# A change to a kernel

A Trainium2 kernel in Tile for eight cores. Each change is traced through the code before it is run; then its result is given, and at the end why.

## The inputs

From the reference program:

~~~python
kernel_name = 'mk_perceiver_d1_seqx_r8_d2a0ea'
~~~

The reference program's inputs, by name, type and shape, before any split over the cores:

~~~text
x: bfloat16 [128, 32, 128]
ctx_768: bfloat16 [128, 257, 96]
L0_xattn_Wq: bfloat16 [128, 1024]
L0_xattn_Wk: bfloat16 [96, 1024]
L0_xattn_Wv: bfloat16 [96, 1024]
L0_xattn_Wo: bfloat16 [1024, 128]
L0_xattn_bo: bfloat16 [128]
L0_attn_mix_k: bfloat16 [1, 1, 128]
L0_attn_mix_v: bfloat16 [1, 1, 128]
L0_attn_mix_r: bfloat16 [1, 1, 128]
L0_attn_W_key: bfloat16 [128, 128]
L0_attn_W_value: bfloat16 [128, 128]
L0_attn_W_receptance: bfloat16 [128, 128]
L0_attn_W_output: bfloat16 [128, 128]
L0_attn_time_decay: bfloat16 [16]
L0_attn_time_first: bfloat16 [16]
L0_ffn_Wr: bfloat16 [8, 128]
L0_ffn_br: bfloat16 [8]
L0_ffn_W1: bfloat16 [8, 512, 128]
L0_ffn_b1: bfloat16 [8, 512]
L0_ffn_W2: bfloat16 [8, 128, 512]
L0_ffn_b2: bfloat16 [8, 128]
~~~

## The kernel

This version passes the check below.

~~~python
from concourse import mybir
from concourse.masks import make_identity
dt = mybir.dt
F = mybir.ActivationFunctionType
A = mybir.AluOpType
AX = mybir.AxisListType
BF, FP = dt.bfloat16, dt.float32
G = 2
NB = 8
SLOW = False
def input_shard_spec():
    ax = ("core_a", "core_b", "hbm")
    return {"x": (ax, None, None), "ctx_768": (ax, None, None)}
class K:
    pass
def load(tc, nc, ins, cp):
    k = K()
    V, S, T, P, D = nc.vector, nc.scalar, nc.tensor, nc.gpsimd, nc.sync
    def c(shape, d, name):
        return cp.tile(shape, d, name=name)
    k.c = c
    k.x = c([128, G, 2, 128], BF, "x_in")
    S.dma_start(out=k.x[:].rearrange("p a i c -> p a (i c)"),
                in_=ins["x"][:, :, :].flatten().rearrange("(a p ic) -> p a ic", a=G, p=128))
    k.wkT = c([128, 8, 96], BF, "wkT")
    k.wqT = c([128, 8, 128], BF, "wqT")
    k.wvT = c([128, 8, 96], BF, "wvT")
    D.dma_start_transpose(k.wkT[:], ins["L0_xattn_Wk"][:, :])
    D.dma_start_transpose(k.wqT[:], ins["L0_xattn_Wq"][:, :])
    k.ctx = c([128, 16, 2, 96], BF, "ctx_nat")
    k.clb = c([128, 16, 96], BF, "clb")
    S.dma_start(out=k.clb[:], in_=ins["ctx_768"][:, 256, :].partition_broadcast(128))
    for lo, hi in ((0, 4), (4, 16)):
        S.dma_start(out=k.ctx[:, lo:hi].rearrange("p b j e -> p b (j e)"),
                    in_=ins["ctx_768"][lo:hi, 0:256, :].rearrange("b (p j) e -> p b (j e)", j=2))
    S.preload_act_table_set("natural_log_exp_and_others")
    k.wo = c([128, 8, 128], BF, "wo")
    P.dma_start(out=k.wo[:], in_=ins["L0_xattn_Wo"][:, :].rearrange("(j p) c -> p j c", p=128))
    k.bo_b = c([128, 128], BF, "bo_b")
    P.dma_start(out=k.bo_b[:], in_=ins["L0_xattn_bo"][:].partition_broadcast(128))
    k.rwn = c([128, 4, 128], BF, "rwn")
    for n, w in enumerate(("W_key", "W_value", "W_receptance", "W_output")):
        P.dma_start(out=k.rwn[:, n, :], in_=ins["L0_attn_" + w][:, :])
    k.sm = c([48, 128], BF, "sm")
    for n, w in enumerate(("mix_k", "mix_v", "mix_r")):
        P.dma_start(out=k.sm[n:n + 1, :], in_=ins["L0_attn_" + w][0, :, :])
    P.dma_start(out=k.sm[3:35, :], in_=ins["L0_ffn_b1"][:, :].rearrange("e (c f) -> (e c) f", f=128))
    k.td = c([1, 2, 16], BF, "td")
    P.dma_start(out=k.td[:, 0, :], in_=ins["L0_attn_time_decay"][:].unsqueeze(0))
    P.dma_start(out=k.td[:, 1, :], in_=ins["L0_attn_time_first"][:].unsqueeze(0))
    k.wr = c([8, 129], BF, "wr")
    P.dma_start(out=k.wr[:, 0:128], in_=ins["L0_ffn_Wr"][:, :])
    P.dma_start(out=k.wr[:, 128:129], in_=ins["L0_ffn_br"][:].unsqueeze(1))
    k.b2 = c([8, 128], BF, "b2")
    P.dma_start(out=k.b2[:], in_=ins["L0_ffn_b2"][:, :])
    k.w1n = c([128, 32, 128], BF, "w1n")
    for q in range(4):
        D.dma_start(out=k.w1n[:, 8 * q:8 * q + 8, :],
                    in_=ins["L0_ffn_W1"][2 * q:2 * q + 2, :, :].rearrange("e (c f) d -> f (e c) d", f=128))
    return k
def setup(nc, k, ps):
    c = k.c
    V, S, T, P, D = nc.vector, nc.scalar, nc.tensor, nc.gpsimd, nc.sync
    wz = c([128, 512], BF, "wz")
    V.memset(wz[:], 0.0)
    warm = ps.tile([128, 512], FP, name="warm", tag="S", bufs=2)
    for _ in range(12):
        T.matmul(warm[:], lhsT=wz[:, 0:128], rhs=wz[:], start=True, stop=True)
    k.ident = c([128, 128], BF, "ident")
    make_identity(nc, k.ident[:])
    k.identf = c([128, 128], FP, "identf")
    P.tensor_copy(k.identf[:], k.ident[:])
    k.eps = c([128, 1], FP, "eps")
    V.memset(k.eps[:], 1e-5)
    k.ctxA = c([128, 16, 2, 128], BF, "ctxA")
    V.memset(k.ctxA[:, :, :, 96:128], 0.0)
    V.memset(k.ctxA[:, :, :, 96:97], 1.0)
    k.ctxT = c([128, 16, 2, 128], BF, "ctxT")
    k.M = c([128, 16, 128], BF, "M")
    V.memset(k.M[:, :, 96:128], 0.0)
    k.os = [c([128, 2, 4, 128], BF, f"os{n}") for n in range(3)]
    k.VO = c([128, 16, 128], BF, "VO")
    k.xn3 = [c([128, 2, 128], FP, f"xn3_{g}") for g in range(G)]
    k.x2T = [c([128, NB, 33], BF, f"x2T{g}") for g in range(G)]
    k.ekp = [c([128, NB, 33], FP, f"ekp{g}") for g in range(G)]
    k.ebp = [c([128, NB, 33], FP, f"ebp{g}") for g in range(G)]
def ctx_prep(nc, k, lo, hi):
    nc.gpsimd.tensor_tensor(k.ctxA[:, lo:hi, :, 0:96], k.ctx[:, lo:hi],
                            k.clb[:, lo:hi].unsqueeze(2).to_broadcast([128, hi - lo, 2, 96]), A.subtract)
    nc.sync.dma_start_transpose(k.ctxT[:, lo:hi].rearrange("e b j p -> e (b j) p"),
                                k.ctxA[:, lo:hi].rearrange("p b j e -> p (b j e)"))
def fold_q(nc, k, ps):
    for j in range(4):
        pm = ps.tile([128, 4, 96], FP, name="pm", tag="psO", bufs=2)
        for q in range(4):
            h = 2 * (4 * (j // 2) + q) + j % 2
            r0 = 64 * (h % 2)
            nc.tensor.matmul(pm[:, q, :], lhsT=k.wqT[r0:r0 + 64, h // 2, :], rhs=k.wkT[r0:r0 + 64, h // 2, :],
                             start=True, stop=True)
        dst = k.M[:, :, 0:96].rearrange("p (a q t) e -> p a t q e", a=2, t=2)[:, j // 2, j % 2]
        if j % 2:
            nc.scalar.activation(dst, pm[:], F.Copy, scale=0.125)
        else:
            nc.vector.tensor_scalar(dst, pm[:], 0.125, None, A.mult)
def fold_v(nc, k, ins, ps):
    nc.gpsimd.memset(k.VO[96:128], 0.0)
    nc.sync.dma_start_transpose(k.wvT[:], ins["L0_xattn_Wv"][:, :])
    for j in range(4):
        pm = ps.tile([96, 4, 128], FP, name="pvo", tag="mm", bufs=2)
        for q in range(4):
            h = 2 * (4 * (j // 2) + q) + j % 2
            r0 = 64 * (h % 2)
            nc.tensor.matmul(pm[:, q, :], lhsT=k.wvT[r0:r0 + 64, h // 2, :], rhs=k.wo[r0:r0 + 64, h // 2, :],
                             start=True, stop=True)
        dst = k.VO[0:96].rearrange("p (a q t) e -> p a t q e", a=2, t=2)[:, j // 2, j % 2]
        if j % 2:
            nc.scalar.activation(dst, pm[:], F.Copy)
        else:
            nc.vector.tensor_copy(dst, pm[:])
def os_pads(nc, k):
    for t in k.os:
        nc.gpsimd.memset(t[:, :, :, 96:128], 0.0)
def prep_rwkv(nc, k, ps):
    c = k.c
    V, S, T, P, D = nc.vector, nc.scalar, nc.tensor, nc.gpsimd, nc.sync
    k.xbo = c([128, G, 2, 128], FP, "xbo")
    P.tensor_tensor(k.xbo[:].rearrange("p a i c -> p (a i) c"), k.x[:].rearrange("p a i c -> p (a i) c"),
                    k.bo_b[:].unsqueeze(1).to_broadcast([128, 2 * G, 128]), A.add)
    rwT = c([128, 4, 128], BF, "rwT")
    D.dma_start_transpose(rwT[:], k.rwn[:].rearrange("o n c -> o (n c)"))
    k.woT = rwT[:, 3, :]
    smT = ps.tile([128, 48], BF, name="smT", tag="mm", bufs=2)
    T.transpose(smT[:, 0:35], k.sm[0:35, :], k.ident[0:35, 0:35])
    cols = c([128, 35], FP, "cols")
    V.tensor_copy(cols[:], smT[:, 0:35])
    k.b1c = cols[:, 3:35]
    om = c([128, 3], FP, "om")
    V.tensor_scalar(om[:], cols[:, 0:3], -1.0, 1.0, A.mult, A.add)
    k.wA = c([128, 3, 128], BF, "wA")
    k.wB = c([128, 3, 128], BF, "wB")
    for n in range(3):
        V.tensor_scalar(k.wA[:, n, :], rwT[:, n, :], cols[:, n:n + 1], None, A.mult)
        V.tensor_scalar(k.wB[:, n, :], rwT[:, n, :], om[:, n:n + 1], None, A.mult)
    tdr = c([1, 2, 16, 8], BF, "tdr")
    V.tensor_copy(tdr[:], k.td[:].unsqueeze(3).to_broadcast([1, 2, 16, 8]))
    one = c([1, 1], BF, "one")
    V.memset(one[:], 1.0)
    ptd = ps.tile([128, 2], FP, name="ptd", tag="mm", bufs=2)
    for n in range(2):
        T.matmul(ptd[:, n:n + 1], lhsT=tdr[:, n, :, :].rearrange("o h e -> o (h e)"), rhs=one[:],
                 start=True, stop=True)
    eu = c([128, 4], FP, "eu")
    S.activation(eu[:, 0:2], ptd[:], F.Exp)
    S.activation(eu[:, 2:3], eu[:, 0:1], F.Exp, scale=-1.0)
    k.wc = c([128, 3], FP, "wc")
    V.tensor_scalar(k.wc[:, 0:1], eu[:, 2:3], 1e-7, None, A.max)
    V.tensor_tensor(k.wc[:, 1:2], k.wc[:, 0:1], eu[:, 1:2], A.mult)
    V.tensor_scalar(k.wc[:, 2:3], k.wc[:, 0:1], 1e-6, None, A.mult)
    tio = c([128, 33], FP, "tio")
    P.iota(tio[:], [[1, 33]], base=0, channel_multiplier=0, allow_small_or_imprecise_dtypes=True)
    dec = c([128, 33], FP, "dec")
    V.tensor_scalar(dec[:], tio[:], eu[:, 0:1], 87.3, A.mult, A.is_le)
    V.tensor_scalar(dec[:], dec[:], k.wc[:, 0:1], None, A.mult)
    V.memset(dec[:, 0:1], 0.0)
    V.memset(dec[:, 32:33], 0.0)
    k.dec = c([128, NB, 33], FP, "dec8")
    P.tensor_copy(k.dec[:], dec[:].unsqueeze(1).to_broadcast([128, NB, 33]))
    k.blk = c([128, 128], BF, "blk")
    P.memset(k.blk[:], 1.0)
    bv = k.blk[:].rearrange("p (h e) -> p h e", e=8)
    P.affine_select(out=bv, in_=bv, pattern=[[-8, 16], [0, 8]], compare_op=A.is_ge, fill=0.0, base=0,
                    channel_multiplier=1)
    P.affine_select(out=bv, in_=bv, pattern=[[8, 16], [0, 8]], compare_op=A.is_ge, fill=0.0, base=7,
                    channel_multiplier=-1)
    for g in range(G):
        for t in (k.x2T[g], k.ekp[g], k.ebp[g]):
            P.memset(t[:, :, 0:1], 0.0)
def prep_ffn(nc, k, ins, ps):
    c = k.c
    V, S, T, P, D = nc.vector, nc.scalar, nc.tensor, nc.gpsimd, nc.sync
    k.w1T = c([128, 32, 128], BF, "w1T")
    k.w2T = c([128, 4, 1024], BF, "w2T")
    for q in range(4):
        D.dma_start_transpose(k.w2T[:, :, 256 * q:256 * q + 256],
                              ins["L0_ffn_W2"][2 * q:2 * q + 2, :, :].rearrange("e d f -> (e d) f"))
    w1m = c([128, 32, 128], BF, "w1m")
    for q in range(4):
        sl = slice(8 * q, 8 * q + 8)
        P.tensor_tensor(w1m[:, sl, 1:128], k.w1n[:, sl, 1:128],
                        k.w1n[:, sl, 0:1].to_broadcast([128, 8, 127]), A.subtract)
        P.tensor_copy(w1m[:, sl, 0], k.b1c[:, sl])
        D.dma_start_transpose(k.w1T[:, sl, :], w1m[:, sl, :].rearrange("f n d -> f (n d)"))
    wrm = c([8, 128], FP, "wrm")
    V.tensor_tensor(wrm[:], k.wr[:, 0:128], k.wr[:, 0:1].to_broadcast([8, 128]), A.subtract)
    V.tensor_copy(wrm[:, 0:1], k.wr[:, 128:129])
    pw = ps.tile([128, 8], FP, name="pw", tag="mm", bufs=2)
    T.transpose(pw[:], wrm[:], k.identf[0:8, 0:8])
    k.wrT = c([128, 8], FP, "wrT")
    V.tensor_copy(k.wrT[:], pw[:])
    k.rank = c([128, 8], FP, "rk")
    P.iota(k.rank[:], [[-1, 8]], base=8, channel_multiplier=0, allow_small_or_imprecise_dtypes=True)
    for g in range(G):
        P.memset(k.xn3[g][:, :, 0:1], 1.0)
def layernorm(nc, k, wp, src, dst, n, c0=0):
    V, S = nc.vector, nc.scalar
    st = wp.tile([128, n, 6], FP, name="st")
    mv = wp.tile([128, n, 2], FP, name="mv")
    for i in range(n):
        V.bn_stats(st[:, i, :], src[:, i, :])
        V.bn_aggr(mv[:, i, :], st[:, i, :])
    rs = wp.tile([128, n, 2], FP, name="rs")
    S.activation(rs[:, :, 0], mv[:, :, 1], F.Ln, bias=k.eps[:])
    S.activation(rs[:, :, 1], rs[:, :, 0], F.Exp, scale=-0.5)
    for i in range(n):
        V.tensor_scalar(dst[:, i, c0:], src[:, i, c0:], mv[:, i, 0:1], rs[:, i, 1:2], A.subtract, A.mult)
def qproj(nc, k, g, wp, ps):
    V, S, T, P = nc.vector, nc.scalar, nc.tensor, nc.gpsimd
    xn = wp.tile([128, 2, 128], BF, name="xn")
    layernorm(nc, k, wp, k.x[:, g], xn, 2)
    pt = ps.tile([128, 2, 128], BF, name="pt", tag="mm", bufs=2)
    for i in range(2):
        T.transpose(pt[:, i, :], xn[:, i, :], k.ident[:])
    xnT = wp.tile([128, 256], BF, name="xnT")
    V.tensor_copy(xnT[:], pt[:].rearrange("p i n -> p (i n)"))
    if g == 0:
        fold_q(nc, k, ps)
    q = wp.tile([128, 16, 2, 128], BF, name="q")
    for h2 in range(8):
        pq = ps.tile([128, 2, 256], FP, name="pq", tag="psO", bufs=2)
        for u in range(2):
            T.matmul(pq[:, u, :], lhsT=k.M[:, 2 * h2 + u, :], rhs=xnT[:], start=True, stop=True)
        dst = q[:, 2 * h2:2 * h2 + 2].rearrange("e h i p -> e h (i p)")
        if h2 % 2 == 0:
            S.activation(dst, pq[:], F.Copy)
        else:
            V.tensor_copy(dst, pq[:])
    return q
def attn(nc, k, g, wp, ps, slow, flags, q, hooks):
    V, S, T, P = nc.vector, nc.scalar, nc.tensor, nc.gpsimd
    OT = wp.tile([128, NB, 512], BF, name="OT")
    for bl in range(NB):
        b = g * NB + bl
        if bl in hooks:
            hooks[bl]()
        cs = slice(16 * bl, 16 * bl + 16)
        sT = ps.tile([128, 2, 512], FP, name="sT", tag="S", bufs=2)
        if slow:
            nm = wp.tile([128, 4], FP, name="nm")
            nmb = wp.tile([128, 4], BF, name="nmb")
            qb = wp.tile([128, 16, 2, 16], BF, name="qb")
            V.tensor_copy(qb[:], q[:, :, :, cs])
            qf = qb[:].rearrange("e h i p -> e (h i p)")
            for t in range(4):
                sn = ps.tile([128, 256], FP, name="sn", tag="mm", bufs=2)
                T.matmul(sn[:], lhsT=qf[:, 128 * t:128 * t + 128],
                         rhs=k.ctxT[:, b].rearrange("e j p -> e (j p)"), start=True, stop=True)
                V.tensor_reduce(nm[:, t:t + 1], sn[:], AX.X, A.max)
            V.tensor_scalar(nmb[:], nm[:], 0.0, -1.0, A.max, A.mult)
        for j in range(2):
            T.matmul(sT[:, j, :], lhsT=k.ctxT[:, b, j, :], rhs=q[:, :, :, cs], start=True, stop=not slow)
            if slow:
                for t in range(4):
                    T.matmul(sT[:, j, 128 * t:128 * t + 128], lhsT=nmb[:, t:t + 1].to_broadcast([128, 128]),
                             rhs=k.ident[:], start=False, stop=(t == 3))
        pT = wp.tile([128, 2, 512], BF, name="pT")
        if slow:
            S.activation(pT[:], sT[:], F.Exp)
        else:
            S.activation(pT[:], sT[:], F.Exp, accum_out=flags[:, b:b + 1])
        o = ps.tile([128, 4, 97], FP, name="o", tag="psO", bufs=2)
        for t in range(4):
            for j in range(2):
                T.matmul(o[:, t, :], lhsT=pT[:, j, 128 * t:128 * t + 128], rhs=k.ctxA[:, b, j, 0:97],
                         start=(t == 0 and j == 0), stop=(j == 1), skip_group_check=True)
        r = wp.tile([128, 4], FP, name="r")
        if slow:
            last = wp.tile([128, 4], FP, name="last")
            S.activation(last[:], nmb[:], F.Exp)
            V.tensor_tensor(r[:], o[:, :, 96], last[:], A.add)
        else:
            V.tensor_scalar(r[:], o[:, :, 96], 1.0, None, A.add)
        V.reciprocal(r[:], r[:])
        os = k.os[(b // 2) % 3]
        for t in range(4):
            V.scalar_tensor_tensor(os[:, bl % 2, t, 0:96], o[:, t, 0:96], r[:, t:t + 1], k.clb[:, b, :],
                                   A.mult, A.add)
        if bl % 2:
            nc.sync.dma_start_transpose(OT[:, bl - 1:bl + 1, :].rearrange("e b (t n) -> e (b t) n", t=4),
                                        os[:].rearrange("n b t e -> n (b t e)"))
    yT = ps.tile([128, 2, 128], FP, name="yT", tag="mm", bufs=2)
    OTv = OT[:].rearrange("e b (h i p) -> e h i b p", h=16, i=2)
    for h in range(16):
        T.matmul(yT[:].rearrange("c i (b p) -> c i b p", b=NB), lhsT=k.VO[:, h, :], rhs=OTv[:, h],
                 start=(h == 0), stop=(h == 15))
    yS = wp.tile([128, 2, 128], FP, name="yS")
    S.activation(yS[:], yT[:], F.Copy)
    y = ps.tile([128, 2, 128], FP, name="y", tag="mm", bufs=2)
    for i in range(2):
        T.transpose(y[:, i, :], yS[:, i, :], k.identf[:])
    x1 = wp.tile([128, 2, 128], FP, name="x1")
    V.tensor_tensor(x1[:], y[:], k.xbo[:, g], A.add)
    return x1
def rwkv(nc, k, g, wp, ps, x1):
    V, S, T, P = nc.vector, nc.scalar, nc.tensor, nc.gpsimd
    xn = wp.tile([128, 2, 128], BF, name="xn2")
    layernorm(nc, k, wp, x1, xn, 2)
    pt = ps.tile([128, 2, 128], BF, name="pt2", tag="mm", bufs=2)
    for i in range(2):
        T.transpose(pt[:, i, :], xn[:, i, :], k.ident[:])
    x2T, ekp, ebp = k.x2T[g], k.ekp[g], k.ebp[g]
    for i in range(2):
        V.tensor_copy(x2T[:, :, 1:33].rearrange("c b (p i) -> c b p i", i=2)[:, :, :, i],
                      pt[:, i, :].rearrange("c (b p) -> c b p", p=16))
    cur, prev = x2T[:, :, 1:33], x2T[:, :, 0:32]
    kv = ps.tile([128, 2, 256], FP, name="kv", tag="psO", bufs=2)
    pr = ps.tile([128, 256], FP, name="pr", tag="mm", bufs=2)
    for n, o in ((0, kv[:, 0, :]), (1, kv[:, 1, :]), (2, pr[:])):
        T.matmul(o, lhsT=k.wA[:, n, :], rhs=cur, start=True, stop=False)
        T.matmul(o, lhsT=k.wB[:, n, :], rhs=prev, start=False, stop=True)
    ek = wp.tile([128, 256], BF, name="ek")
    S.activation(ek[:], kv[:, 0, :], F.Exp)
    eb = ps.tile([128, 256], FP, name="eb", tag="mm", bufs=2)
    T.matmul(eb[:], lhsT=k.blk[:], rhs=ek[:], start=True, stop=True)
    V.tensor_tensor(ekp[:, :, 1:33], kv[:, 1, :].rearrange("c (b t) -> c b t", b=NB),
                    ek[:].rearrange("c (b t) -> c b t", b=NB), A.mult)
    S.activation(ebp[:, :, 1:33], eb[:].rearrange("c (b t) -> c b t", b=NB), F.Copy)
    rc = wp.tile([128, 256], FP, name="rc")
    V.tensor_scalar(rc[:], pr[:], -43.0, None, A.max)
    S.activation(rc[:], rc[:], F.Exp, scale=-1.0)
    S.activation(rc[:], rc[:], F.Ln, bias=1.0)
    S.activation(rc[:], rc[:], F.Exp, scale=-1.0)
    za = wp.tile([128, NB, 33], FP, name="za")
    zb = wp.tile([128, NB, 33], FP, name="zb")
    fl = lambda t: t[:].rearrange("c b t -> c (b t)")
    V.tensor_tensor_scan(fl(zb), fl(ebp), fl(k.dec), 0.0, A.add, A.mult)
    V.tensor_tensor_scan(fl(za), fl(ekp), fl(k.dec), 0.0, A.add, A.mult)
    v3 = lambda t: t[:].rearrange("c (b t) -> c b t", b=NB)
    den = wp.tile([128, 256], FP, name="den")
    num = wp.tile([128, 256], FP, name="num")
    V.scalar_tensor_tensor(v3(den), ebp[:, :, 1:33], k.wc[:, 1:2], zb[:, :, 0:32], A.mult, A.add)
    V.tensor_scalar(den[:], den[:], k.wc[:, 2:3], 2.0 ** -20, A.max, A.mult)
    S.activation(den[:], den[:], F.Ln)
    S.activation(den[:], den[:], F.Exp, scale=-1.0)
    V.scalar_tensor_tensor(v3(num), ekp[:, :, 1:33], k.wc[:, 1:2], za[:, :, 0:32], A.mult, A.add)
    V.scalar_tensor_tensor(num[:], num[:], 2.0 ** -20, rc[:], A.mult, A.mult)
    rw = wp.tile([128, 2, 128], BF, name="rw")
    V.tensor_tensor(rw[:], num[:].rearrange("c (q i) -> c i q", i=2), den[:].rearrange("c (q i) -> c i q", i=2),
                    A.mult)
    po = ps.tile([128, 2, 128], FP, name="po2", tag="mm", bufs=2)
    for i in range(2):
        T.matmul(po[:, i, :], lhsT=rw[:, i, :], rhs=k.woT, start=True, stop=True)
    x2 = wp.tile([128, 2, 128], FP, name="x2")
    V.tensor_tensor(x2[:], po[:], x1[:], A.add)
    return x2
def ffn(nc, k, g, wp, ps, x2, outb):
    V, S, T, P = nc.vector, nc.scalar, nc.tensor, nc.gpsimd
    xn = k.xn3[g]
    layernorm(nc, k, wp, x2, xn, 2, c0=1)
    pt = ps.tile([128, 2, 128], FP, name="pt3", tag="mm", bufs=2)
    for i in range(2):
        T.transpose(pt[:, i, :], xn[:, i, :], k.identf[:])
    xb = wp.tile([128, 256], BF, name="xb")
    V.tensor_copy(xb[:], pt[:].rearrange("p i n -> p (i n)"))
    xf = wp.tile([128, 2, 128], FP, name="xf")
    S.activation(xf[:], pt[:], F.Copy)
    pl = ps.tile([128, 2, 8], FP, name="plg", tag="mm", bufs=2)
    for i in range(2):
        T.matmul(pl[:, i, :], lhsT=xf[:, i, :], rhs=k.wrT[:], start=True, stop=True)
    mx = wp.tile([128, 2], FP, name="mx")
    lg = wp.tile([128, 2, 8], FP, name="lg")
    V.tensor_reduce(mx[:], pl[:], AX.X, A.max)
    V.tensor_tensor(lg[:], pl[:], mx[:].unsqueeze(2).to_broadcast([128, 2, 8]), A.is_equal)
    V.tensor_tensor(lg[:], lg[:], k.rank[:].unsqueeze(1).to_broadcast([128, 2, 8]), A.mult)
    mx2 = wp.tile([128, 2], FP, name="mx2")
    V.tensor_reduce(mx2[:], lg[:], AX.X, A.max)
    oh = wp.tile([128, 2, 8], FP, name="oh")
    ohb = wp.tile([128, 2, 8], BF, name="ohb")
    V.tensor_tensor(oh[:], lg[:], mx2[:].unsqueeze(2).to_broadcast([128, 2, 8]), A.is_equal)
    V.tensor_copy(ohb[:], oh[:])
    poh = ps.tile([8, 256], BF, name="poh", tag="mm", bufs=2)
    for i in range(2):
        T.transpose(poh[:, 128 * i:128 * i + 128], ohb[:, i, :], k.ident[:])
    ohT = wp.tile([8, 256], BF, name="ohT")
    V.tensor_copy(ohT[:], poh[:])
    pb = ps.tile([128, 2, 128], FP, name="pb", tag="mm", bufs=2)
    for i in range(2):
        T.matmul(pb[:, i, :], lhsT=ohT[:, 128 * i:128 * i + 128], rhs=k.b2[:], start=True, stop=True)
    acc = wp.tile([128, 2, 128], FP, name="acc")
    V.tensor_tensor(acc[:], pb[:], x2[:], A.add)
    for e in range(8):
        hp = ps.tile([128, 4, 256], FP, name="hp", tag="S", bufs=2)
        hs = wp.tile([128, 4, 256], BF, name="hs")
        for q in range(4):
            T.matmul(hp[:, q, :], lhsT=k.w1T[:, 4 * e + q, :], rhs=xb[:], start=True, stop=True)
        if e in (1, 4, 6):
            V.tensor_scalar(hs[:], hp[:], 0.0, None, A.max)
        else:
            S.activation(hs[:], hp[:], F.Relu)
        y = ps.tile([128, 2, 128], FP, name="yf", tag="psO", bufs=2)
        for i in range(2):
            for q in range(4):
                T.matmul(y[:, i, :], lhsT=hs[:, q, 128 * i:128 * i + 128], rhs=k.w2T[:, q, 128 * e:128 * e + 128],
                         start=(q == 0), stop=(q == 3))
        for i in range(2):
            V.scalar_tensor_tensor(outb[:, g, i, :] if e == 7 else acc[:, i, :], y[:, i, :], oh[:, i, e:e + 1],
                                   acc[:, i, :], A.mult, A.add)
def kernel(tc, ins, outs):
    nc = tc.nc
    out = outs[0]
    with tc.sbuf_pool(name="cst", bufs=1) as cp, tc.sbuf_pool(name="wrk", bufs=2) as wp, \
            tc.psum_pool(name="ps", bufs=1) as ps:
        outb = cp.tile([128, G, 2, 128], BF, name="outb")
        every = [cp.tile([128, 8, 256], BF, name=f"every{g}") for g in range(G)]
        flags = cp.tile([128, 16], FP, name="flags")
        k = load(tc, nc, ins, cp)
        setup(nc, k, ps)
        ctx_prep(nc, k, 0, 2)
        q0 = qproj(nc, k, 0, wp, ps)
        ctx_prep(nc, k, 2, 4)
        os_pads(nc, k)
        def h0():
            ctx_prep(nc, k, 4, 8)
        def h2():
            ctx_prep(nc, k, 8, 12)
            fold_v(nc, k, ins, ps)
        def h4():
            prep_rwkv(nc, k, ps)
            ctx_prep(nc, k, 12, 16)
        x1 = [None] * G
        x2 = [None] * G
        x1[0] = attn(nc, k, 0, wp, ps, SLOW, flags, q0, {0: h0, 2: h2, 4: h4})
        q1 = qproj(nc, k, 1, wp, ps)
        x2[0] = rwkv(nc, k, 0, wp, ps, x1[0])
        x1[1] = attn(nc, k, 1, wp, ps, SLOW, flags, q1, {0: lambda: prep_ffn(nc, k, ins, ps)})
        x2[1] = rwkv(nc, k, 1, wp, ps, x1[1])
        for g in range(G):
            ffn(nc, k, g, wp, ps, x2[g], outb)
        with tc.collective(replica_groups=[list(range(8))], shared_outs=[e[:] for e in every], sems=G) as cc:
            for g in range(G):
                cc.remote_dma_broadcast_einops(every[g][:], outb[:, g].rearrange("p i c -> p (i c)"),
                                               remote_sem=cc.sems[g], repeat="R p f -> S p R f")
            for g in range(G):
                cc.wait_inc(cc.sems[g], 16, acquire=[every[g][:]])
        of = out[:, :, :].flatten().rearrange("(r a p ic) -> a p r ic", r=8, a=G, p=128)
        for g in range(G):
            nc.sync.dma_start(out=of[g], in_=every[g][:])
~~~

## The check

Each version is built for the chip and then run in the instruction-level simulator with its race detector on. The run must end, and the outputs must be finite and agree with the reference within bounds. A version can fail by a data race, a semaphore race, a deadlock, NaN or inf, wrong values, a read of memory that it has not written, or a refusal by the build. The simulator fills memory that was never written with NaN and refuses most reads of bytes that still belong to an earlier tile. Tile gives a tile its slot at its first write; tiles of one tag take their slots in the order in which the code first writes them, while other ready work may be reordered; a deadlock over slots is found when the kernel is built.

## Change 1, to the kernel above

~~~diff
--- before.py
+++ after.py
@@ -7,6 +7,7 @@
 BF, FP = dt.bfloat16, dt.float32
 G = 2
 NB = 8
+RAW = 4
 SLOW = False
 def input_shard_spec():
     ax = ("core_a", "core_b", "hbm")
@@ -20,51 +21,63 @@
         return cp.tile(shape, d, name=name)
     k.c = c
     k.x = c([128, G, 2, 128], BF, "x_in")
-    S.dma_start(out=k.x[:].rearrange("p a i c -> p a (i c)"),
-                in_=ins["x"][:, :, :].flatten().rearrange("(a p ic) -> p a ic", a=G, p=128))
     k.wkT = c([128, 8, 96], BF, "wkT")
     k.wqT = c([128, 8, 128], BF, "wqT")
     k.wvT = c([128, 8, 96], BF, "wvT")
+    k.ctxA = c([128, 16, 2, 128], BF, "ctxA")
+    k.ctx = c([128, 16, 2, 96], BF, "ctx")
     D.dma_start_transpose(k.wkT[:], ins["L0_xattn_Wk"][:, :])
+    S.dma_start(out=k.x[:].rearrange("p a i c -> p a (i c)"),
+                in_=ins["x"][:, :, :].flatten().rearrange("(a p ic) -> p a ic", a=G, p=128))
     D.dma_start_transpose(k.wqT[:], ins["L0_xattn_Wq"][:, :])
-    k.ctx = c([128, 16, 2, 96], BF, "ctx_nat")
+    def ctx_load(eng, lo, hi):
+        eng.dma_start(out=k.ctx[:, lo:hi].rearrange("p b j e -> p b (j e)"),
+                      in_=ins["ctx_768"][lo:hi, 0:256, :].rearrange("b (p j) e -> p b (j e)", j=2))
+    k.cl = c([16, 96], BF, "cl")
+    S.dma_start(out=k.cl[:], in_=ins["ctx_768"][:, 256, :])
+    for j in range(2):
+        S.dma_start(out=k.ctxA[:, 0:RAW, j, 0:96],
+                    in_=ins["ctx_768"][0:RAW, 0:256, :].rearrange("b (p j) e -> p b j e", j=2)[:, :, j])
+    k.clr = c([1, 16, 97], BF, "clr")
+    S.dma_start(out=k.clr[:, :, 0:96], in_=ins["ctx_768"][:, 256, :].unsqueeze(0))
     k.clb = c([128, 16, 96], BF, "clb")
-    S.dma_start(out=k.clb[:], in_=ins["ctx_768"][:, 256, :].partition_broadcast(128))
-    for lo, hi in ((0, 4), (4, 16)):
-        S.dma_start(out=k.ctx[:, lo:hi].rearrange("p b j e -> p b (j e)"),
-                    in_=ins["ctx_768"][lo:hi, 0:256, :].rearrange("b (p j) e -> p b (j e)", j=2))
+    S.dma_start(out=k.clb[:, RAW:], in_=ins["ctx_768"][RAW:, 256, :].partition_broadcast(128))
+    ctx_load(S, RAW, 8)
+    ctx_load(D, 8, 16)
     S.preload_act_table_set("natural_log_exp_and_others")
     k.wo = c([128, 8, 128], BF, "wo")
+    k.bo_b = c([128, 128], BF, "bo_b")
+    k.rwn = c([128, 4, 128], BF, "rwn")
+    k.sm = c([48, 128], BF, "sm")
+    k.td = c([1, 2, 16], BF, "td")
+    k.wr = c([8, 129], BF, "wr")
+    k.b2 = c([8, 128], BF, "b2")
+    k.w1n = c([128, 32, 128], BF, "w1n")
+    return k
+def load_rest(nc, k, ins):
+    P = nc.gpsimd
     P.dma_start(out=k.wo[:], in_=ins["L0_xattn_Wo"][:, :].rearrange("(j p) c -> p j c", p=128))
-    k.bo_b = c([128, 128], BF, "bo_b")
     P.dma_start(out=k.bo_b[:], in_=ins["L0_xattn_bo"][:].partition_broadcast(128))
-    k.rwn = c([128, 4, 128], BF, "rwn")
     for n, w in enumerate(("W_key", "W_value", "W_receptance", "W_output")):
         P.dma_start(out=k.rwn[:, n, :], in_=ins["L0_attn_" + w][:, :])
-    k.sm = c([48, 128], BF, "sm")
     for n, w in enumerate(("mix_k", "mix_v", "mix_r")):
         P.dma_start(out=k.sm[n:n + 1, :], in_=ins["L0_attn_" + w][0, :, :])
     P.dma_start(out=k.sm[3:35, :], in_=ins["L0_ffn_b1"][:, :].rearrange("e (c f) -> (e c) f", f=128))
-    k.td = c([1, 2, 16], BF, "td")
     P.dma_start(out=k.td[:, 0, :], in_=ins["L0_attn_time_decay"][:].unsqueeze(0))
     P.dma_start(out=k.td[:, 1, :], in_=ins["L0_attn_time_first"][:].unsqueeze(0))
-    k.wr = c([8, 129], BF, "wr")
+    for q in range(4):
+        P.dma_start(out=k.w1n[:, 8 * q:8 * q + 8, :],
+                    in_=ins["L0_ffn_W1"][2 * q:2 * q + 2, :, :].rearrange("e (c f) d -> f (e c) d", f=128))
     P.dma_start(out=k.wr[:, 0:128], in_=ins["L0_ffn_Wr"][:, :])
     P.dma_start(out=k.wr[:, 128:129], in_=ins["L0_ffn_br"][:].unsqueeze(1))
-    k.b2 = c([8, 128], BF, "b2")
     P.dma_start(out=k.b2[:], in_=ins["L0_ffn_b2"][:, :])
-    k.w1n = c([128, 32, 128], BF, "w1n")
-    for q in range(4):
-        D.dma_start(out=k.w1n[:, 8 * q:8 * q + 8, :],
-                    in_=ins["L0_ffn_W1"][2 * q:2 * q + 2, :, :].rearrange("e (c f) d -> f (e c) d", f=128))
-    return k
 def setup(nc, k, ps):
     c = k.c
     V, S, T, P, D = nc.vector, nc.scalar, nc.tensor, nc.gpsimd, nc.sync
     wz = c([128, 512], BF, "wz")
     V.memset(wz[:], 0.0)
     warm = ps.tile([128, 512], FP, name="warm", tag="S", bufs=2)
-    for _ in range(12):
+    for _ in range(16):
         T.matmul(warm[:], lhsT=wz[:, 0:128], rhs=wz[:], start=True, stop=True)
     k.ident = c([128, 128], BF, "ident")
     make_identity(nc, k.ident[:])
@@ -72,9 +85,11 @@
     P.tensor_copy(k.identf[:], k.ident[:])
     k.eps = c([128, 1], FP, "eps")
     V.memset(k.eps[:], 1e-5)
-    k.ctxA = c([128, 16, 2, 128], BF, "ctxA")
-    V.memset(k.ctxA[:, :, :, 96:128], 0.0)
-    V.memset(k.ctxA[:, :, :, 96:97], 1.0)
+    P.memset(k.ctxA[:, :, :, 97:128], 0.0)
+    P.memset(k.ctxA[:, :, :, 96:97], 1.0)
+    V.memset(k.clr[:, :, 96:97], 1.0)
+    k.ones = c([1, 128], BF, "ones")
+    V.memset(k.ones[:], 1.0)
     k.ctxT = c([128, 16, 2, 128], BF, "ctxT")
     k.M = c([128, 16, 128], BF, "M")
     V.memset(k.M[:, :, 96:128], 0.0)
@@ -84,6 +99,23 @@
     k.x2T = [c([128, NB, 33], BF, f"x2T{g}") for g in range(G)]
     k.ekp = [c([128, NB, 33], FP, f"ekp{g}") for g in range(G)]
     k.ebp = [c([128, NB, 33], FP, f"ebp{g}") for g in range(G)]
+def cl_prep(nc, k, ps):
+    k.clT = k.c([128, 16], FP, "clT")
+    k.clZ = k.c([128, 16], BF, "clZ")
+    nc.vector.memset(k.clT[:], 0.0)
+    nc.vector.memset(k.clZ[:], 0.0)
+    pc = ps.tile([96, 16], BF, name="pc", tag="mm", bufs=2)
+    nc.tensor.transpose(pc[:], k.cl[:], k.ident[0:16, 0:16])
+    nc.vector.tensor_copy(k.clT[0:96, :], pc[:])
+    nc.vector.tensor_copy(k.clZ[0:96, RAW:], pc[:, RAW:])
+def ctx_raw(nc, k, ps, lo, hi):
+    for lo in range(lo, hi, 2):
+        pt = ps.tile([128, 2, 2, 128], BF, name="pct", tag="mm", bufs=2)
+        for b in range(2):
+            for j in range(2):
+                nc.tensor.transpose(pt[:, b, j, :], k.ctxA[:, lo + b, j, :], k.ident[:])
+        for b in range(2):
+            nc.vector.tensor_scalar(k.ctxT[:, lo + b], pt[:, b], k.clT[:, lo + b:lo + b + 1], None, A.subtract)
 def ctx_prep(nc, k, lo, hi):
     nc.gpsimd.tensor_tensor(k.ctxA[:, lo:hi, :, 0:96], k.ctx[:, lo:hi],
                             k.clb[:, lo:hi].unsqueeze(2).to_broadcast([128, hi - lo, 2, 96]), A.subtract)
@@ -117,6 +149,13 @@
             nc.scalar.activation(dst, pm[:], F.Copy)
         else:
             nc.vector.tensor_copy(dst, pm[:])
+def fold_vs(nc, k, ps):
+    k.VOs = k.c([128, 128], BF, "VOs")
+    nc.gpsimd.memset(k.VOs[96:128, :], 0.0)
+    pm = ps.tile([96, 128], FP, name="pvs", tag="mm", bufs=2)
+    for j in range(8):
+        nc.tensor.matmul(pm[:], lhsT=k.wvT[:, j, :], rhs=k.wo[:, j, :], start=(j == 0), stop=(j == 7))
+    nc.vector.tensor_copy(k.VOs[0:96, :], pm[:])
 def os_pads(nc, k):
     for t in k.os:
         nc.gpsimd.memset(t[:, :, :, 96:128], 0.0)
@@ -181,6 +220,7 @@
     k.w1T = c([128, 32, 128], BF, "w1T")
     k.w2T = c([128, 4, 1024], BF, "w2T")
     for q in range(4):
+        V.tensor_copy(k.w2T[0:1, 0, 256 * q:256 * q + 1], k.r[0:1, 8 + q, 0:1])
         D.dma_start_transpose(k.w2T[:, :, 256 * q:256 * q + 256],
                               ins["L0_ffn_W2"][2 * q:2 * q + 2, :, :].rearrange("e d f -> (e d) f"))
     w1m = c([128, 32, 128], BF, "w1m")
@@ -235,13 +275,14 @@
         else:
             V.tensor_copy(dst, pq[:])
     return q
-def attn(nc, k, g, wp, ps, slow, flags, q, hooks):
+def attn(nc, k, g, wp, ps, slow, q, hooks):
     V, S, T, P = nc.vector, nc.scalar, nc.tensor, nc.gpsimd
     OT = wp.tile([128, NB, 512], BF, name="OT")
     for bl in range(NB):
         b = g * NB + bl
         if bl in hooks:
             hooks[bl]()
+        raw = b < RAW
         cs = slice(16 * bl, 16 * bl + 16)
         sT = ps.tile([128, 2, 512], FP, name="sT", tag="S", bufs=2)
         if slow:
@@ -263,35 +304,56 @@
                     T.matmul(sT[:, j, 128 * t:128 * t + 128], lhsT=nmb[:, t:t + 1].to_broadcast([128, 128]),
                              rhs=k.ident[:], start=False, stop=(t == 3))
         pT = wp.tile([128, 2, 512], BF, name="pT")
+        S.activation(pT[:], sT[:], F.Exp)
+        o = ps.tile([128, 4, 97], FP, name="o", tag="psO", bufs=2)
         if slow:
-            S.activation(pT[:], sT[:], F.Exp)
-        else:
-            S.activation(pT[:], sT[:], F.Exp, accum_out=flags[:, b:b + 1])
-        o = ps.tile([128, 4, 97], FP, name="o", tag="psO", bufs=2)
+            el = ps.tile([1, 4, 128], FP, name="el", tag="mm", bufs=2)
+            for t in range(4):
+                T.matmul(el[:, t, :], lhsT=nmb[:, t:t + 1], rhs=k.ident[:], start=True, stop=True)
+            er = wp.tile([1, 4, 128], BF, name="er")
+            S.activation(er[:], el[:], F.Exp)
+            last = wp.tile([128, 4], FP, name="last")
+            S.activation(last[:], nmb[:], F.Exp)
+        if raw:
+            if slow:
+                for t in range(4):
+                    T.matmul(o[:, t, :], lhsT=er[:, t, :], rhs=k.clr[:, b, :], start=(t == 0), stop=False,
+                             skip_group_check=True)
+            else:
+                T.matmul(o[:], lhsT=k.ones[:], rhs=k.clr[:, b, :].unsqueeze(1).to_broadcast([1, 4, 97]),
+                         start=True, stop=False, skip_group_check=True)
         for t in range(4):
             for j in range(2):
                 T.matmul(o[:, t, :], lhsT=pT[:, j, 128 * t:128 * t + 128], rhs=k.ctxA[:, b, j, 0:97],
-                         start=(t == 0 and j == 0), stop=(j == 1), skip_group_check=True)
-        r = wp.tile([128, 4], FP, name="r")
-        if slow:
-            last = wp.tile([128, 4], FP, name="last")
-            S.activation(last[:], nmb[:], F.Exp)
-            V.tensor_tensor(r[:], o[:, :, 96], last[:], A.add)
+                         start=(not raw and t == 0 and j == 0), stop=(j == 1), skip_group_check=True)
+        r = k.r[:, b, :]
+        if raw:
+            V.reciprocal(r, o[:, :, 96])
         else:
-            V.tensor_scalar(r[:], o[:, :, 96], 1.0, None, A.add)
-        V.reciprocal(r[:], r[:])
+            if slow:
+                V.tensor_tensor(r, o[:, :, 96], last[:], A.add)
+            else:
+                V.tensor_scalar(r, o[:, :, 96], 1.0, None, A.add)
+            V.reciprocal(r, r)
+        late = bl >= NB - 2
         os = k.os[(b // 2) % 3]
-        for t in range(4):
-            V.scalar_tensor_tensor(os[:, bl % 2, t, 0:96], o[:, t, 0:96], r[:, t:t + 1], k.clb[:, b, :],
-                                   A.mult, A.add)
-        if bl % 2:
+        V.tensor_tensor(os[:, bl % 2, :, 0:96], o[:, :, 0:96], r.unsqueeze(2).to_broadcast([128, 4, 96]), A.mult)
+        if late:
+            pz = ps.tile([128, 4, 128], BF, name="pz", tag="mm", bufs=2)
+            for t in range(4):
+                T.transpose(pz[:, t, :], os[:, bl % 2, t, :], k.ident[:])
+            V.tensor_copy(OT[:, bl, :], pz[:].rearrange("e t n -> e (t n)"))
+        elif bl % 2:
             nc.sync.dma_start_transpose(OT[:, bl - 1:bl + 1, :].rearrange("e b (t n) -> e (b t) n", t=4),
                                         os[:].rearrange("n b t e -> n (b t e)"))
     yT = ps.tile([128, 2, 128], FP, name="yT", tag="mm", bufs=2)
     OTv = OT[:].rearrange("e b (h i p) -> e h i b p", h=16, i=2)
     for h in range(16):
         T.matmul(yT[:].rearrange("c i (b p) -> c i b p", b=NB), lhsT=k.VO[:, h, :], rhs=OTv[:, h],
-                 start=(h == 0), stop=(h == 15))
+                 start=(h == 0), stop=False)
+    T.matmul(yT[:].rearrange("c i (b p) -> c i b p", b=NB), lhsT=k.VOs[:],
+             rhs=k.clZ[:, g * NB:g * NB + NB].unsqueeze(1).unsqueeze(3).to_broadcast([128, 2, NB, 16]),
+             start=False, stop=True)
     yS = wp.tile([128, 2, 128], FP, name="yS")
     S.activation(yS[:], yT[:], F.Copy)
     y = ps.tile([128, 2, 128], FP, name="y", tag="mm", bufs=2)
@@ -411,27 +473,31 @@
             tc.psum_pool(name="ps", bufs=1) as ps:
         outb = cp.tile([128, G, 2, 128], BF, name="outb")
         every = [cp.tile([128, 8, 256], BF, name=f"every{g}") for g in range(G)]
-        flags = cp.tile([128, 16], FP, name="flags")
         k = load(tc, nc, ins, cp)
+        k.r = cp.tile([128, 16, 4], FP, name="r_all")
         setup(nc, k, ps)
-        ctx_prep(nc, k, 0, 2)
+        cl_prep(nc, k, ps)
         q0 = qproj(nc, k, 0, wp, ps)
-        ctx_prep(nc, k, 2, 4)
+        ctx_raw(nc, k, ps, 0, RAW)
+        ctx_prep(nc, k, 4, 6)
+        ctx_prep(nc, k, 6, 8)
         os_pads(nc, k)
+        load_rest(nc, k, ins)
         def h0():
-            ctx_prep(nc, k, 4, 8)
+            pass
         def h2():
             ctx_prep(nc, k, 8, 12)
             fold_v(nc, k, ins, ps)
+            fold_vs(nc, k, ps)
         def h4():
             prep_rwkv(nc, k, ps)
             ctx_prep(nc, k, 12, 16)
         x1 = [None] * G
         x2 = [None] * G
-        x1[0] = attn(nc, k, 0, wp, ps, SLOW, flags, q0, {0: h0, 2: h2, 4: h4})
+        x1[0] = attn(nc, k, 0, wp, ps, SLOW, q0, {0: h0, 2: h2, 4: h4})
         q1 = qproj(nc, k, 1, wp, ps)
         x2[0] = rwkv(nc, k, 0, wp, ps, x1[0])
-        x1[1] = attn(nc, k, 1, wp, ps, SLOW, flags, q1, {0: lambda: prep_ffn(nc, k, ins, ps)})
+        x1[1] = attn(nc, k, 1, wp, ps, SLOW, q1, {0: lambda: prep_ffn(nc, k, ins, ps)})
         x2[1] = rwkv(nc, k, 1, wp, ps, x1[1])
         for g in range(G):
             ffn(nc, k, g, wp, ps, x2[g], outb)
~~~

### Trace

1. Hunks in order.
   - `RAW = 4` is new.
   - `load`: `ctxA` moves here. New `cl` [16,96], `clr` [1,16,97]. Batches 0–3 go straight into `ctxA[:, 0:4, j, 0:96]`; `clb` is filled only for `RAW:`; `ctx` only for 4–8 (ACT) and 8–16 (SP). The gpsimd loads move to `load_rest`.
   - `setup`: 16 warm matmuls; pads of `ctxA` on gpsimd; `clr` column 96; `ones`.
   - New `cl_prep` (tag mm), `ctx_raw` (tag mm), `fold_vs` (tag mm).
   - `prep_ffn`: a one-element copy from `k.r` into `k.w2T` before each W2 transpose.
   - `attn`: `clr` seeds `o`; `r` lives in `k.r[:, b, :]`; `clb` is no longer added; the last two batches transpose on TensorE; `VOs` matmul joins `yT`.
   - `kernel`: `flags` goes, `r_all` [128,16,4] comes, hooks change.

2. Raw context, batches 0–3. Who writes `ctxA[:, 0:4]`? Columns 0:96 come from two DMAs (j=0,1), 97:128 from `P.memset(k.ctxA[:, :, :, 97:128], 0.0)`, 96 from the memset to 1. All 128 columns exist before `ctx_raw` transposes. For lo=0 and lo=2 the tile `pct` is [128,2,2,128] bf16, 1024 bytes, inside one bank. Row 96 of `ctxT` becomes 1, but `M[:, :, 96:128]` is zero, so q's row 96 is zero. `clT` is fp32, zeroed on all 128 rows, then rows 0:96 are filled, so the subtraction reads written bytes.

3. `cl_prep`: `pc` [96,16] bf16 is a transpose of [16,96] with `ident[0:16, 0:16]`, a unit-step even run, which the Trainium skill's PSUM page says lands each element at its own address. `clZ[0:96, 4:]` is filled and columns 0:4 stay zero. Closed.

4. Seeding `o`. Could the seed be lost or doubled? `T.matmul(o[:], lhsT=k.ones[:], ...)` writes 4·97 = 388 fp32 columns, 1552 bytes of one bank, with `start=True`. For a raw batch the later `start` is `not raw and ...`, false, so all eight matmuls add onto set bits. For b=4 the t=0, j=0 matmul starts and the other columns find cleared bits, so they overwrite first and then add. The seed row is [cl, 1], which supplies the last token's weight exp(0)=1 and its value. `V.reciprocal(r, o[:, :, 96])` therefore needs no +1 there.

5. Does the lost `clb` addition change values? For b≥4, `os` holds Σp(ctx−cl)/(1+Σp). The missing cl enters yT through `VOs`, the sum over eight blocks of `wvT[:, j, :]`ᵀ·`wo[:, j, :]`, that is, over all 16 heads. `clZ` for g=0 is zero in columns 0–3 and cl in 4–7; for g=1 it is cl in 8–15. The rhs broadcasts [128,8] to [128,2,8,16], matching "c i b p". `stop=False` at h=15 and `stop=True` on the extra one form one group. Algebra holds.

6. Late batches, bl=6 and 7. `pz` [128,4,128] bf16 is 1024 bytes; `os` pads 96:128 are zeroed by `os_pads`. Column order "t n" agrees with the DMA form used for bl 0–5. `bl == 7` no longer issues a DMA, and bl=6 never did, so no column of OT is missed.

7. `clb` and `ctx` readers: `ctx_prep` is called for (4,6), (6,8), (8,12), (12,16). All lie in the loaded ranges 4–16; no read of the unfilled 0–3 remains.

8. Slots of tag mm: two slots. `pc`, `pt`, `pct`, `pvo`, `pvs`, `pz`, `yT`, `y` are each consumed by a copy that needs no later mm tile. `pvs` needs `wo` and `wvT`, whose DMAs wait on nothing of this tag. No cycle appears. Added SBUF is about 4 KiB (`clr` 3104 bytes and some small tiles) against a total well under the limit.

9. `load_rest` is traced after `os_pads` and before the hooks, so `wo`, `rwn`, `sm`, `td`, `w1n`, `wr`, `b2` are written before `fold_v`, `prep_rwkv`, `prep_ffn` and `ffn` read them.

10. The gate in `prep_ffn`: `V.tensor_copy(k.w2T[0:1, 0, 256 * q:256 * q + 1], k.r[0:1, 8 + q, 0:1])`. Who writes `k.r[0:1, 8..11, 0:1]` before this read? `r_all` is made in `kernel` with no memset. Its only writer is `attn`, through `r = k.r[:, b, :]`, at the reciprocal (or the `tensor_scalar` add first). After group 0 the rows b=0..7 are written.

11. When is the hook run? `x1[1] = attn(nc, k, 1, ..., {0: lambda: prep_ffn(nc, k, ins, ps)})`. In group 1's first trip, bl=0, b=8, `hooks[bl]()` stands before the scores, before `o`, and before the write of `k.r[:, 8, :]`. So q=0 reads row 8, q=1 row 9, q=2 row 10, q=3 row 11, and all four writes come later in the code. Could dependency tracking turn the copy into a wait for the later write? Tracking follows code order: a read ahead of a write makes the later write wait for the read, not the reverse. The copy thus reads unwritten bytes on every schedule.

12. Would it be harmless? The copied value lands in `w2T[0, 0, 256q]`, which the following DMA transpose overwrites, so the outputs would be unharmed. But the source bytes belong to a constant tile never written there; the simulator holds NaN in them, and this copy's read of unwritten memory fails by itself.

13. Weighing: steps 2–9 close for values, slots and legality. Step 11 is certain on every schedule: the first trip of the gate, q=0, reads `k.r[0:1, 8, 0:1]` before anything wrote it. Because the value never reaches an output, wrong numbers are not expected; the forecast is a stop at the unwritten read, with a NaN report on the same copy as the nearest alternative.

Verdict before the run: it reads memory that it has not written, or goes out of bounds (chance of passing: 7 in 100).

### Result

The version read memory that it had not written, or went out of bounds.

~~~text
concourse.bass_interp.WorkerFailure: Worker process crashed during simulation: 1 (exit code 1), 2 (exit code 1), 3 (exit code 1), 4 (exit code 1), 5 (exit code 1), 6 (exit code 1), 7 (exit code 1), 8 (exit code 1)
Worker 1 raised RuntimeError: Attempt to read data for sbuf tensor r_all_134 (id: 26) accessed memory that's uninitialized
(The other workers' errors are in this exception's `raised`, and on stderr.)
~~~

## Trying a fix

Step 11 found this fault. The message's sbuf tensor `r_all_134` (id: 26) is the tile `r_all` behind `k.r`, reported by worker 1; all eight workers crashed. A repair must trace `prep_ffn` after rows 8 to 11 are written; hook 4 does so and keeps the gate.

~~~diff
--- before.py
+++ after.py
@@ -498,5 +498,5 @@
         q1 = qproj(nc, k, 1, wp, ps)
         x2[0] = rwkv(nc, k, 0, wp, ps, x1[0])
-        x1[1] = attn(nc, k, 1, wp, ps, SLOW, q1, {0: lambda: prep_ffn(nc, k, ins, ps)})
+        x1[1] = attn(nc, k, 1, wp, ps, SLOW, q1, {4: lambda: prep_ffn(nc, k, ins, ps)})
         x2[1] = rwkv(nc, k, 1, wp, ps, x1[1])
         for g in range(G):
~~~

At `bl` = 4 of group 1 the code has already written `k.r` for b = 8 to 11, exactly the rows that q = 0 to 3 read, so each copy waits on a real producer. The products of `prep_ffn` are first read in `ffn`, still later. Its `pw` tile takes an mm slot between consumed tiles, and no space is added. The remaining risk is a fault in the late batches or the `VOs` sum that the crash hid, which looks small. Chance of passing: 88 in 100.

The patched version passed the check.

The run confirms that a gate traced after batches 8 to 11 reads written rows; the patched version was not run on a chip. The patch cures the fault and keeps rows 8 to 11. It gives up the chance for the rest of `prep_ffn` to be traced before those batches. "A repair must trace `prep_ffn`" later is too strong: gate copies that read rows of group 0 would need no move, and with rows 8 to 11 kept only the gate copies, each with its W2 transpose, need to move, for q = 0 to 3 to hooks 1 to 4.

## Why change 1 failed

Tile orders a read after the writes that stand ahead of it in the code; a write that stands later is no producer for it. Before the change `prep_ffn` read nothing that `attn` writes: the W2 transposes had no gate copy, and `r` was a tile of each batch, written and read inside that batch.

On a chip only the checker objects as far as values go. The stray element lands in `w2T`, and the W2 transpose, ordered after the copy, overwrites `k.w2T[:, :, 256 * q:256 * q + 256]` including that element. The gate would merely fail to delay the load; not run.

The trace in hindsight. Step 11 decided it, and step 12 rightly found the value overwritten.

Step 8's "Added SBUF is about 4 KiB" holds, before any padding. `clr` alone is 16·97·2 = 3104 bytes, `cl` 192, `ones` 256, `VOs` 256, `r_all` 256, `clT` 64 and `clZ` 32, together 4160, but the new `er` adds nothing since `SLOW` is False, and `flags` (64) and the `r` slots (2·16) leave, so the net is 4064: the figure stands. Its "well under the limit" was not added up; the patched version settles that space suffices. Step 8 is inexact where it says each listed mm tile is "consumed by a copy": `pct` is read by a subtract and `y` by an add, though neither needs a later mm tile. The patched version also passes with the seeding, `VOs` and the mm slots as the change left them, in the order that this run took.

To carry over. When a read is added, even a tiny copy meant only to make a load wait for earlier work, check in code order that the bytes it reads were already written, hook call position included.
